# Clean-up of the scratch carving helper and of the layout of several chained statements in the four-layer GNN kernel

A Trainium2 kernel in raw Bass, reviewed for correctness before it was run.

## The reference

~~~python
import numpy as np
import jax
import jax.numpy as jnp
def _softmax(x, axis=-1):
    return jax.nn.softmax(x, axis=axis)
def _gelu(x):
    return jax.nn.gelu(x, approximate=True)
def _silu(x):
    return jax.nn.silu(x)
def _sigmoid(x):
    return jax.nn.sigmoid(x)
def _layernorm(x, axis=-1, eps=1e-05):
    m = jnp.mean(x, axis=axis, keepdims=True)
    v = jnp.var(x, axis=axis, keepdims=True)
    return (x - m) / jnp.sqrt(v + eps)
def _scatter_add(tgt, idx, src, axis=0):
    return tgt.at[idx].add(src)
def _segment_sum(src, seg, n):
    return jax.ops.segment_sum(src, seg, n)
kernel_name = 'mk_gnn_preln_d4_gnn_r32_7c934a'
def setup_inputs(seed: int=0):
    np.random.seed(seed)
    _w = jnp.asarray
    def _rec_inputs():
        import jax
        import jax.numpy as jnp
        _gk = jax.random.key(seed)
        x = -0.000202 + 1 * jax.random.normal(jax.random.fold_in(_gk, 1), (3125, 64), jnp.float32)
        _s = jax.random.randint(jax.random.fold_in(_gk, 2), (25000,), 0, 3125, jnp.int32)
        _d = jax.random.randint(jax.random.fold_in(_gk, 3), (25000,), 0, 3125, jnp.int32)
        _loop = jnp.arange(3125, dtype=jnp.int32)
        src = jnp.concatenate([_s, _d, _loop])
        dst = jnp.concatenate([_d, _s, _loop])
        _o = jnp.argsort(dst, stable=True)
        src = src[_o]
        dst = dst[_o]
        edge_attr_32 = 0.000196303 + 1.00016 * jax.random.normal(jax.random.fold_in(_gk, 12), (53125, 32), jnp.float32)
        return (x, src, dst, edge_attr_32)
    x, src, dst, edge_attr_32 = _rec_inputs()
    def _L0_gnn_setup():
        import jax, jax.numpy as jnp
        import numpy as np
        N_NODES = 3125
        N_EDGES = 50000
        D = 64
        def _sage_layer(h, src, dst, W_self, W_neigh, b, n_nodes):
            msg = h[src]
            agg = jax.ops.segment_sum(msg, dst, num_segments=n_nodes)
            deg = jax.ops.segment_sum(jnp.ones((src.shape[0], 1), h.dtype), dst, num_segments=n_nodes)
            h_neigh = agg / jnp.maximum(deg, 1.0)
            return h @ W_self + h_neigh @ W_neigh + b
        key = jax.random.key(seed)
        ks = jax.random.split(key, 9)
        x = jax.random.normal(ks[0], (N_NODES, D), dtype=jnp.float32)
        src = jax.random.randint(ks[1], (N_EDGES,), 0, N_NODES, dtype=jnp.int64)
        dst = jax.random.randint(ks[2], (N_EDGES,), 0, N_NODES, dtype=jnp.int64)
        s = 1.0 / np.sqrt(D)
        W_self1 = jax.random.normal(ks[3], (D, D), dtype=jnp.float32) * s
        W_neigh1 = jax.random.normal(ks[4], (D, D), dtype=jnp.float32) * s
        b1 = jnp.zeros((D,), dtype=jnp.float32)
        W_self2 = jax.random.normal(ks[5], (D, D), dtype=jnp.float32) * s
        W_neigh2 = jax.random.normal(ks[6], (D, D), dtype=jnp.float32) * s
        b2 = jnp.zeros((D,), dtype=jnp.float32)
        return {'x': x, 'src': src, 'dst': dst, 'W_self1': W_self1, 'W_neigh1': W_neigh1, 'b1': b1, 'W_self2': W_self2, 'W_neigh2': W_neigh2, 'b2': b2}
    _L0_gnn_all = _L0_gnn_setup()
    _L0_gnn_in = {k: v for k, v in _L0_gnn_all.items() if k in ('W_self1', 'W_neigh1', 'b1', 'W_self2', 'W_neigh2', 'b2')}
    del _L0_gnn_all
    def _L1_gnn_setup():
        import jax, jax.numpy as jnp
        import numpy as np
        N_NODES = 3125
        N_EDGES = 50000
        D_IN = 64
        D_HID = 64
        key = jax.random.key(seed)
        k_x, k_e, k_wl, k_wr, k_b = jax.random.split(key, 5)
        x = jax.random.normal(k_x, (N_NODES, D_IN), dtype=jnp.float32)
        edge_index = jax.random.randint(k_e, (2, N_EDGES), 0, N_NODES, dtype=jnp.int64)
        scale = 1.0 / np.sqrt(D_IN)
        W_l = jax.random.uniform(k_wl, (D_IN, D_HID), jnp.float32, -scale, scale)
        W_r = jax.random.uniform(k_wr, (D_IN, D_HID), jnp.float32, -scale, scale)
        b = jax.random.uniform(k_b, (D_HID,), jnp.float32, -scale, scale)
        return {'x': x, 'edge_index': edge_index, 'W_l': W_l, 'W_r': W_r, 'b': b}
    _L1_gnn_all = _L1_gnn_setup()
    _L1_gnn_in = {k: v for k, v in _L1_gnn_all.items() if k in ('W_l', 'W_r', 'b')}
    del _L1_gnn_all
    def _L2_gnn_setup():
        import jax, jax.numpy as jnp
        import numpy as np
        EPS = 0.001
        def _cheb_edge_weights(edge_index, n_nodes):
            row, col = (edge_index[0], edge_index[1])
            mask = (row != col).astype(jnp.float32)
            deg = jax.ops.segment_sum(mask, row, num_segments=n_nodes)
            dinv = jnp.where(deg > 0, jax.lax.rsqrt(jnp.maximum(deg, 1.0)), 0.0)
            return -dinv[row] * dinv[col] * mask
        def _instance_norm(x, gamma, beta):
            m = jnp.mean(x)
            v = jnp.mean(jnp.square(x - m))
            return (x - m) * jax.lax.rsqrt(v + EPS) * gamma + beta
        key = jax.random.key(seed)
        ks = jax.random.split(key, 4)
        N, E, C, D = (50000, 25000, 64, 3)
        x = jax.random.normal(ks[0], (N, C), jnp.float32)
        edge_index = jax.random.randint(ks[1], (2, E), 0, N, jnp.int32)
        W0 = jax.random.normal(ks[2], (D, C, C), jnp.float32) * 0.05
        W1 = jax.random.normal(ks[3], (D, C, C), jnp.float32) * 0.05
        b = jnp.zeros((D, C), jnp.float32)
        gamma = jnp.ones((D,), jnp.float32)
        beta = jnp.zeros((D,), jnp.float32)
        return {'x': x, 'edge_index': edge_index, 'W0': W0, 'W1': W1, 'b': b, 'gamma': gamma, 'beta': beta}
    _L2_gnn_all = _L2_gnn_setup()
    _L2_gnn_in = {k: v for k, v in _L2_gnn_all.items() if k in ('W0', 'W1', 'b', 'gamma', 'beta')}
    del _L2_gnn_all
    def _L3_gnn_setup():
        import jax, jax.numpy as jnp
        import numpy as np
        N, D, E, ED, L = (3125, 64, 25000, 32, 5)
        LN_EPS = 1e-05
        def _leaky(x):
            return jax.nn.leaky_relu(x, negative_slope=0.1)
        key = jax.random.key(seed)
        ks = jax.random.split(key, 16)
        s = 0.05
        return {'x': jax.random.normal(ks[0], (N, D), dtype=jnp.float32), 'edge_index': jax.random.randint(ks[1], (2, E), 0, N, dtype=jnp.int64), 'edge_attr': jax.random.normal(ks[2], (E, ED), dtype=jnp.float32), 'W1': jax.random.normal(ks[3], (L, D, 2 * D), dtype=jnp.float32) * s, 'b1': jnp.zeros((L, 2 * D), dtype=jnp.float32), 'W2': jax.random.normal(ks[4], (L, 2 * D, D), dtype=jnp.float32) * s, 'b2': jnp.zeros((L, D), dtype=jnp.float32), 'We1': jax.random.normal(ks[5], (L, ED, D), dtype=jnp.float32) * s, 'be1': jnp.zeros((L, D), dtype=jnp.float32), 'We2': jax.random.normal(ks[6], (L, D, D), dtype=jnp.float32) * s, 'be2': jnp.zeros((L, D), dtype=jnp.float32), 'res_w': jnp.ones((L,), dtype=jnp.float32), 'dot_scale': jnp.ones((L,), dtype=jnp.float32), 'ln_g': jnp.ones((L, D), dtype=jnp.float32), 'ln_b': jnp.zeros((L, D), dtype=jnp.float32)}
    _L3_gnn_all = _L3_gnn_setup()
    _L3_gnn_in = {k: v for k, v in _L3_gnn_all.items() if k in ('W1', 'b1', 'W2', 'b2', 'We1', 'be1', 'We2', 'be2', 'res_w', 'dot_scale', 'ln_g', 'ln_b')}
    del _L3_gnn_all
    return {'x': x, 'src': src, 'dst': dst, 'edge_attr_32': edge_attr_32, 'L0_gnn_W_self1': _L0_gnn_in['W_self1'], 'L0_gnn_W_neigh1': _L0_gnn_in['W_neigh1'], 'L0_gnn_b1': _L0_gnn_in['b1'], 'L0_gnn_W_self2': _L0_gnn_in['W_self2'], 'L0_gnn_W_neigh2': _L0_gnn_in['W_neigh2'], 'L0_gnn_b2': _L0_gnn_in['b2'], 'L1_gnn_W_l': _L1_gnn_in['W_l'], 'L1_gnn_W_r': _L1_gnn_in['W_r'], 'L1_gnn_b': _L1_gnn_in['b'], 'L2_gnn_W0': _L2_gnn_in['W0'], 'L2_gnn_W1': _L2_gnn_in['W1'], 'L2_gnn_b': _L2_gnn_in['b'], 'L2_gnn_gamma': _L2_gnn_in['gamma'], 'L2_gnn_beta': _L2_gnn_in['beta'], 'L3_gnn_W1': _L3_gnn_in['W1'], 'L3_gnn_b1': _L3_gnn_in['b1'], 'L3_gnn_W2': _L3_gnn_in['W2'], 'L3_gnn_b2': _L3_gnn_in['b2'], 'L3_gnn_We1': _L3_gnn_in['We1'], 'L3_gnn_be1': _L3_gnn_in['be1'], 'L3_gnn_We2': _L3_gnn_in['We2'], 'L3_gnn_be2': _L3_gnn_in['be2'], 'L3_gnn_res_w': _L3_gnn_in['res_w'], 'L3_gnn_dot_scale': _L3_gnn_in['dot_scale'], 'L3_gnn_ln_g': _L3_gnn_in['ln_g'], 'L3_gnn_ln_b': _L3_gnn_in['ln_b']}
def reference(x, src, dst, edge_attr_32, L0_gnn_W_self1, L0_gnn_W_neigh1, L0_gnn_b1, L0_gnn_W_self2, L0_gnn_W_neigh2, L0_gnn_b2, L1_gnn_W_l, L1_gnn_W_r, L1_gnn_b, L2_gnn_W0, L2_gnn_W1, L2_gnn_b, L2_gnn_gamma, L2_gnn_beta, L3_gnn_W1, L3_gnn_b1, L3_gnn_W2, L3_gnn_b2, L3_gnn_We1, L3_gnn_be1, L3_gnn_We2, L3_gnn_be2, L3_gnn_res_w, L3_gnn_dot_scale, L3_gnn_ln_g, L3_gnn_ln_b):
    import jax
    import jax.numpy as jnp
    def _L0_gnn_ref(x, src, dst, W_self1, W_neigh1, b1, W_self2, W_neigh2, b2):
        import jax, jax.numpy as jnp
        import numpy as np
        N_NODES = 3125
        N_EDGES = 50000
        D = 64
        def _sage_layer(h, src, dst, W_self, W_neigh, b, n_nodes):
            msg = h[src]
            agg = jax.ops.segment_sum(msg, dst, num_segments=n_nodes)
            deg = jax.ops.segment_sum(jnp.ones((src.shape[0], 1), h.dtype), dst, num_segments=n_nodes)
            h_neigh = agg / jnp.maximum(deg, 1.0)
            return h @ W_self + h_neigh @ W_neigh + b
        n = x.shape[0]
        h = _sage_layer(x, src, dst, W_self1, W_neigh1, b1, n)
        h = _sage_layer(h, src, dst, W_self2, W_neigh2, b2, n)
        return h
    def _L1_gnn_ref(x, edge_index, W_l, W_r, b):
        import jax, jax.numpy as jnp
        import numpy as np
        N_NODES = 3125
        N_EDGES = 50000
        D_IN = 64
        D_HID = 64
        src = edge_index[0]
        dst = edge_index[1]
        n = x.shape[0]
        msg = x[src]
        s = jax.ops.segment_sum(msg, dst, num_segments=n)
        cnt = jax.ops.segment_sum(jnp.ones((src.shape[0],), x.dtype), dst, num_segments=n)
        agg = s / jnp.maximum(cnt, 1.0)[:, None]
        out = agg @ W_l + x @ W_r + b
        return jax.nn.relu(out)
    def _L2_gnn_ref(x, edge_index, W0, W1, b, gamma, beta):
        import jax, jax.numpy as jnp
        import numpy as np
        EPS = 0.001
        def _cheb_edge_weights(edge_index, n_nodes):
            row, col = (edge_index[0], edge_index[1])
            mask = (row != col).astype(jnp.float32)
            deg = jax.ops.segment_sum(mask, row, num_segments=n_nodes)
            dinv = jnp.where(deg > 0, jax.lax.rsqrt(jnp.maximum(deg, 1.0)), 0.0)
            return -dinv[row] * dinv[col] * mask
        def _instance_norm(x, gamma, beta):
            m = jnp.mean(x)
            v = jnp.mean(jnp.square(x - m))
            return (x - m) * jax.lax.rsqrt(v + EPS) * gamma + beta
        n = x.shape[0]
        row, col = (edge_index[0], edge_index[1])
        w = _cheb_edge_weights(edge_index, n)
        depth = W0.shape[0]
        x1 = None
        for i in range(depth):
            Tx1 = jax.ops.segment_sum(w[:, None] * x[row], col, num_segments=n)
            x = x @ W0[i].T + Tx1 @ W1[i].T + b[i]
            x = _instance_norm(x, gamma[i], beta[i])
            if i == 0:
                x1 = x
            elif i < depth - 1:
                x = jax.nn.relu(x)
        return jax.nn.relu((x + x1) / 2)
    def _L3_gnn_ref(x, edge_index, edge_attr, W1, b1, W2, b2, We1, be1, We2, be2, res_w, dot_scale, ln_g, ln_b):
        import jax, jax.numpy as jnp
        import numpy as np
        N, D, E, ED, L = (3125, 64, 25000, 32, 5)
        LN_EPS = 1e-05
        def _leaky(x):
            return jax.nn.leaky_relu(x, negative_slope=0.1)
        src, dst = (edge_index[0], edge_index[1])
        n = x.shape[0]
        for l in range(W1.shape[0]):
            h = _leaky(x @ W1[l] + b1[l]) @ W2[l] + b2[l]
            e = _leaky(edge_attr @ We1[l] + be1[l]) @ We2[l] + be2[l]
            msg = h[src] * e * dot_scale[l]
            agg = jax.ops.segment_sum(msg, dst, num_segments=n)
            out = x + agg * res_w[l]
            mu = jnp.mean(out, axis=-1, keepdims=True)
            var = jnp.mean(jnp.square(out - mu), axis=-1, keepdims=True)
            x = (out - mu) * jax.lax.rsqrt(var + LN_EPS) * ln_g[l] + ln_b[l]
        return x
    edge_index = jnp.stack([src, dst])
    h = jnp.maximum(_layernorm(x, axis=-1), 0.0)
    x = x + _L0_gnn_ref(h, src, dst, L0_gnn_W_self1, L0_gnn_W_neigh1, L0_gnn_b1, L0_gnn_W_self2, L0_gnn_W_neigh2, L0_gnn_b2)
    h = jnp.maximum(_layernorm(x, axis=-1), 0.0)
    x = x + _L1_gnn_ref(h, edge_index, L1_gnn_W_l, L1_gnn_W_r, L1_gnn_b)
    h = jnp.maximum(_layernorm(x, axis=-1), 0.0)
    x = x + _L2_gnn_ref(h, edge_index, L2_gnn_W0, L2_gnn_W1, L2_gnn_b, L2_gnn_gamma, L2_gnn_beta)
    h = jnp.maximum(_layernorm(x, axis=-1), 0.0)
    x = x + _L3_gnn_ref(h, edge_index, edge_attr_32, L3_gnn_W1, L3_gnn_b1, L3_gnn_W2, L3_gnn_b2, L3_gnn_We1, L3_gnn_be1, L3_gnn_We2, L3_gnn_be2, L3_gnn_res_w, L3_gnn_dot_scale, L3_gnn_ln_g, L3_gnn_ln_b)
    return x
_drawn_inputs = setup_inputs
def setup_inputs(seed=0):
    import zlib
    import numpy as np
    out = dict(_drawn_inputs(seed))
    spreads = {'L0_gnn_b1': (0.0, 0.1),
     'L0_gnn_b2': (0.0, 0.1),
     'L2_gnn_b': (0.0, 0.1),
     'L2_gnn_gamma': (1.0, 0.2),
     'L2_gnn_beta': (0.0, 0.355),
     'L3_gnn_b1': (0.0, 0.1),
     'L3_gnn_b2': (0.0, 0.1),
     'L3_gnn_be1': (0.0, 0.1),
     'L3_gnn_be2': (0.0, 0.1),
     'L3_gnn_res_w': (1.0, 0.2),
     'L3_gnn_dot_scale': (1.0, 0.2),
     'L3_gnn_ln_g': (1.0, 0.2),
     'L3_gnn_ln_b': (0.0, 0.1)}
    factors = {}
    for name, (base, spread) in spreads.items():
        noise = np.random.default_rng([zlib.crc32(name.encode()), seed]).standard_normal(out[name].shape)
        drawn = base * np.exp(spread * noise) if base else spread * noise
        out[name] = jnp.asarray(drawn.astype(out[name].dtype))
    for name, factor in factors.items():
        out[name] = (out[name] * factor).astype(out[name].dtype)
    return out
~~~

## The kernel before

This version passed the check below.

Parts that the change does not touch are left out, as marked.

~~~python
import concourse.bass as bass
from concourse import mybir
from contextlib import ExitStack
NODES, D, EDGES, ED, LAYERS = 3125, 64, 53125, 32, 5
P = 128
NB = -(-NODES // P)
NPAD = NB * P
TILES = -(-EDGES // P)
EPAD = TILES * P
QUAD = 4
QUADS = TILES // QUAD
SLOTS = 4
ROUNDS = QUADS // SLOTS
BANK = 512
STAGES = 2 + 1 + 3 + LAYERS
LAST_BLOCK = NODES - (NB - 1) * P
ROWS = TILES // 4
PAIRS = (NB + 1) // 2
MASKS = 2 * PAIRS
DENSE = STAGES - LAYERS
SPAN = 12
KEYS = NB * SPAN
ACOLS = NODES + SPAN - 1
PW = 3 * D + 2
OUTS = 8
HALF = (NB + 1) // 2
HALVES = (slice(0, HALF), slice(HALF, NB))
CHUNKS = ((0, 8), (8, 16), (16, NB))
COUNTED = 6
EARLY = 16
UNITS = -(-NB // QUAD)
ZEROED = 5
SHARE = 8
assert TILES % (QUAD * SLOTS) == 0
def gnn_program(nc, x, src_t, dst_t, dst_r, attr_t, w_self1, w_neigh1, b_1, w_self2, w_neigh2, b_2,
                w_l, w_r, b_m, w0_t, w1_t, b_c, gamma, beta, w1, b1_t, w2, b2, we1, be1_t, we2, be2,
                res_w, dot_scale, ln_g, ln_b, ln_g_t, ln_b_t, out):
    f32, i32, bf16 = mybir.dt.float32, mybir.dt.int32, mybir.dt.bfloat16
    ALU, ACT, AX = mybir.AluOpType, mybir.ActivationFunctionType, mybir.AxisListType
    ctx = ExitStack()
    with ctx:
        def sb(name, shape, dt=f32):
            return ctx.enter_context(nc.sbuf_tensor(name, shape, dt))
        def sem(name):
            return ctx.enter_context(nc.semaphore(name))
        def bc(ap, axis, n):
            a = ap.unsqueeze(axis)
            shape = list(a.shape)
            shape[axis] = n
            return a.to_broadcast(shape)
        table = nc.dram_tensor("table", (NPAD, D), f32, kind="Internal").ap()
        saved_tables = nc.dram_tensor("saved_tables", (P, 5 * TILES), f32, kind="Internal").ap()
        tile_range = nc.dram_tensor("tile_range", (2, TILES), f32, kind="Internal").ap()
        adj = sb("adj", [P, NB, ACOLS], bf16)
        flat = adj[:, :, :].rearrange("p c n -> p (c n)")
        taken = [0]
        def carve(shape, dt=f32, at=None):
            size = 1
            for n in shape[1:]:
                size *= n
            if at is not None:
                taken[0] = at
            halves = size * (1 if dt == bf16 else 2)
            lo = taken[0]
            taken[0] = lo + halves + halves % 2
            assert taken[0] <= NB * ACOLS, "adj's memory is full"
            t = flat[0:shape[0], lo:lo + halves]
            if dt != bf16:
                t = t.bitcast(dt)
            names = "abcd"[:len(shape) - 1]
            if len(names) > 1:
                t = t.rearrange(f"p ({' '.join(names)}) -> p {' '.join(names)}", **dict(zip(names, shape[1:])))
            return t
        tables = carve([P, 5, TILES])
        idx_all = tables[:, 0, :].bitcast(i32)
        window_at = tables[:, 1, :].bitcast(i32)
        dst_lo = tables[:, 2, :]
        near = tables[:, 3:5, :].rearrange("p w t -> p t w")
        rows = carve([P, SLOTS, QUAD, D])
        onehot = carve([P, 2, QUAD, P])
        masked = carve([P, 2, QUAD, 2, D])
        msg = carve([P, 2, QUAD, 2, D])
        attr = carve([P, SLOTS, QUAD * P])[0:ED]
        act_e = carve([P, 2, QUAD * P])
        XT = carve([P, NPAD])
        hid_z = carve([P, 2, BANK])
        hid = carve([P, QUAD, BANK])
        S0 = carve([P, NB, D])
        rows_buf = S0.rearrange("p b d -> p (b d)")
        H = carve([P, NB, D])
        W1 = carve([P, LAYERS, 2, 2 * D])
        B1 = carve([P, LAYERS])
        W2 = carve([P, LAYERS, D])
        B2 = carve([P, LAYERS, D])
        WE1 = carve([P, LAYERS, 2, D])[0:ED]
        BE1 = carve([P, LAYERS])
        WE2 = carve([P, LAYERS, 2, D])
        BE2 = carve([P, LAYERS, D])
        BE2r = carve([P, LAYERS, D])
        BE2p = carve([P, 3, LAYERS, D], bf16)
        BE2s = carve([P, LAYERS, D], bf16)
        RW = carve([P, LAYERS])
        DS = carve([P, LAYERS])
        LGT = carve([P, LAYERS])
        LBT = carve([P, LAYERS])
        LG = carve([P, LAYERS, D])
        LB = carve([P, LAYERS, D])
        onehot_src = carve([P, 2, QUAD, P])
        hot_hi = carve([P, 2, 2, QUAD, MASKS])
        set_up_from = taken[0]
        dst_hi = carve([P, TILES])
        src_lo = carve([P, TILES])
        out_hi = carve([P, TILES])
        cmp = carve([P, TILES])
        masks = carve([P, TILES, MASKS])
        taken[0] -= 2 * TILES * MASKS
        src_i = carve([P, TILES], i32)
        dst_i = carve([P, TILES], i32)
# ... lines 119 to 128 left out
        first_block = carve([P, TILES])
        bank_of = carve([P, TILES])
        window_f = carve([P, TILES])
        spread = carve([P, 4])
        early_zero = [c for c in range(NB) if c * ACOLS >= 10 * TILES and (c + 1) * ACOLS <= set_up_from]
        late_zero = [c for c in range(NB) if c not in early_zero][::-1]
        not_loop = sb("not_loop", [P, TILES])
        spread_i = sb("spread_i", [P, 1], i32)
        iota_lo = sb("iota_lo", [P, P])
        iota_hi = sb("iota_hi", [P, MASKS])
        idx_slot = sb("idx_slot", [P, SLOTS * QUAD], i32)
        low_slot = sb("low_slot", [P, SLOTS * QUAD])
        X = sb("X", [P, NB, D])
        X1 = sb("X1", [P, NB, D])
        cat = sb("cat", [P, NB, 2 * D])
        turned_rows = sb("turned_rows", [P, 2, BANK])
        parts = sb("parts", [P, NB, PW], bf16)
        stat = sb("stat", [P, 8, NB])
        real = sb("real", [P, NB])
        rdeg = sb("rdeg", [P, NB])
        dinv = sb("dinv", [P, NB])
        ndinv = sb("ndinv", [P, NB])
        ident = sb("ident", [P, P])
        ones = sb("ones", [P, P])
        part = sb("part", [P, 8])
        outs = sb("outs", [P, NB])
        loops = sb("loops", [P, NB])
        eps5 = sb("eps5", [P, 1])
        eps3 = sb("eps3", [P, 1])
        zero = sb("zero", [P, 1])
        pick = sb("pick", [P, P], bf16)
        Wp = sb("Wp", [P, 6, D])
        Bp = sb("Bp", [P, 6, D])
        gam = sb("gam", [P, 3])
        bet = sb("bet", [P, 3])
        iota_key = sb("iota_key", [P, KEYS], mybir.dt.float16)
        iota_low = sb("iota_low", [P, P], mybir.dt.float16)
        all_but_last = flat[:, 0:(NB - 1) * (ACOLS + P)].rearrange("p (c n) -> p c n", n=ACOLS + P)[:, :, 0:P]
        loops_diagonal = X1[:, :, :].rearrange("p b d -> p (b d)").bitcast(bf16).rearrange("p (c n) -> p c n", n=P)
        diagonals = ((loops_diagonal[:, 0:NB - 1, :], all_but_last),
                     (loops_diagonal[:, NB - 1:NB, 0:ACOLS - (NB - 1) * P], adj[:, NB - 1:NB, (NB - 1) * P:ACOLS]))
        both = X1[:, :, :].rearrange("p b d -> p (b d)").bitcast(bf16)
        hot_key = both[:, 0:4 * KEYS].rearrange("p (s k) -> p s k", s=4)
        counts = both[:, 4 * KEYS:8 * KEYS].rearrange("p (s k) -> p s k", s=4)
        hot_low = turned_rows[:, :, :].rearrange("p a b -> p (a b)").bitcast(bf16).rearrange("p (s k) -> p s k", k=P)
        edge_keys = parts[:, :, :].rearrange("p b d -> p (b d)")[:, 0:6 * TILES].bitcast(f32)            .rearrange("p (k t) -> p k t", k=3)
        key = edge_keys[:, 0, :]
        src_low = edge_keys[:, 1, :]
        first_i = edge_keys[:, 2, :].bitcast(i32)
        agg_ps = ctx.enter_context(nc.psum_tensor("agg_ps", [P, 4 * BANK], f32))
        z_ps = ctx.enter_context(nc.psum_tensor("z_ps", [P, 2, BANK], f32))
        e_ps = ctx.enter_context(nc.psum_tensor("e_ps", [P, 2, BANK], f32))
        edges_in = sem("edges_in")
        loaded = sem("loaded")
        range_out = sem("range_out")
        range_in = sem("range_in")
        consts = sem("consts")
        flag_ready = sem("flag_ready")
        dve = sem("dve")
        hist_hot = sem("hist_hot")
        hist_done = sem("hist_done")
        early_due = sem("early_due")
        table_due = sem("table_due")
        table_in = sem("table_in")
        idx_in = [sem(f"idx_in{j}") for j in range(SLOTS)]
        idx_seen = sem("idx_seen")
        gathered = [sem(f"gathered{j}") for j in range(SLOTS)]
        masked_ready = sem("masked_ready")
        hot_ready = sem("hot_ready")
        msg_ready = sem("msg_ready")
        scattered = sem("scattered")
        cleared = sem("cleared")
        attr_in = [sem(f"attr_in{j}") for j in range(SLOTS)]
        z_ready = sem("z_ready")
        acted = sem("acted")
        e_ready = sem("e_ready")
        node_in = sem("node_in")
        turned = sem("turned")
        xt_ready = sem("xt_ready")
        square_in = sem("square_in")
        squared = sem("squared")
        power_in = sem("power_in")
        power_rooted = sem("power_rooted")
        rows_in = sem("rows_in")
        rows_turned = sem("rows_turned")
        rows_copied = sem("rows_copied")
        hid_ps_ready = sem("hid_ps_ready")
        hid_z_ready = sem("hid_z_ready")
        hid_ready = sem("hid_ready")
        rows_projected = sem("rows_projected")
        projected = sem("projected")
# ... lines 220 to 232 left out
        counted = sem("counted")
        counts_ready = sem("counts_ready")
        added = sem("added")
        diagonal_ready = sem("diagonal_ready")
# ... lines 237 to 244 left out
        cat_turned = sem("cat_turned")
        cat_copied = sem("cat_copied")
        cat_out = sem("cat_out")
        cat_taken = sem("cat_taken")
# ... lines 249 to 251 left out
        NQ = -(-NB // QUAD)
# ... lines 253 to 280 left out
        ALL_IN = 16 * (len(weights) + len(nodes))
        block = ctx.enter_context(nc.Block())
        def wait(eng, semaphore, value):
            if not isinstance(value, int) or value > 0:
                eng.wait_ge(semaphore, value)
        def rounds(eng, body, peel, end=ROUNDS):
# ... lines 287 to 353 left out
        def _(pool):
# ... lines 355 to 366 left out
            nc.gpsimd.iota(iota_low[:, :], [[1, P]], base=0, channel_multiplier=0,
                           allow_small_or_imprecise_dtypes=True).then_inc(consts, 1)
            nc.gpsimd.iota(iota_key[:, :], [[1, KEYS]], base=0, channel_multiplier=0,
                           allow_small_or_imprecise_dtypes=True).then_inc(consts, 1)
            pool.wait_ge(consts, 12)
# ... lines 372 to 378 left out
            def program(wide):
                if wide == 1:
# ... lines 381 to 396 left out
                    pool.wait_ge(nb_ready, 3 * NQ)
                    for of, at in diagonals:
                        nc.gpsimd.tensor_tensor(at, at, of, ALU.add).then_inc(loops_off, 1)
                for s in range(STAGES - (DENSE if wide == 1 else 0)):
                    pool.wait_ge(table_in, 32 * (s + 1))
                    def gathers(i):
                        for j in range(SLOTS):
# ... lines 404 to 406 left out
                            for k in range(QUAD):
                                at = j * QUAD + k
                                nc.gpsimd.indirect_dma_start(
                                    out=rows[:, j, k, :], out_offset=None, in_=table,
                                    in_offset=bass.IndirectOffsetOnAxis(ap=idx_slot[:, at:at + 1], axis=0),
                                ).then_inc(gathered[j], 16)
                    rounds(pool, gathers, s == 0)
            branch(pool, program)
        @block.scalar
        def _(act):
            def program(wide):
                def copy_turned(k):
                    for g in range(NQ):
                        b0, n = dims(g)
                        act.wait_ge(turned, NQ * k + g + 1)
                        nc.scalar.activation(XT[:, b0 * P:(b0 + n) * P], z_ps[:, g % 2, 0:n * P], ACT.Copy)\
                          .then_inc(xt_ready, 1)
                roots = [0]
# ... lines 425 to 444 left out
                def copy_rows(l, k):
                    _, n = dims(2 * k)
                    high = P if n > 1 else D
                    to, of = XT[0:high, k * BANK:k * BANK + n * P], z_ps[0:high, k % 2, 0:n * P]
                    act.wait_ge(rows_turned, (UNITS + 1) // 2 * l + k + 1)
                    if l == 0:
                        nc.scalar.activation(to, of, ACT.Copy).then_inc(rows_copied, 1)
                    else:
                        nc.scalar.activation(to, of, ACT.Identity, bias=LBT[0:high, l - 1:l],
# ... lines 454 to 467 left out
                        act.wait_ge(power_in, len(CHUNKS) * k + c + 1)
                        nc.scalar.activation(stat[:, 1, b0:b1], stat[:, 1, b0:b1], ACT.Sqrt, bias=eps5[:, :],
                                             scale=1.0 / D).then_inc(power_rooted, 1)
                    square(0)
                    root_of(0)
                    square(1)
                    if k < LAYERS:
                        copy_rows(k, 0)
                    root_of(1)
                    square(2)
                    if 0 < k < LAYERS:
                        bias_hidden(k, 0)
                    root_of(2)
                    if k == 0:
                        bias_hidden(k, 0)
                for l in range(LAYERS):
                    norm_rows(l)
                    for u in range(1, UNITS):
                        if u % 2 == 0:
                            copy_rows(l, u // 2)
                        bias_hidden(l, u)
                    def activate(i):
                        for j in range(SLOTS):
                            act.wait_ge(z_ready, i * SLOTS + (QUADS * l + j + 1))
                            wait(act, e_ready, i * SLOTS + (QUADS * l + j - 1))
                            nc.scalar.activation(act_e[:, j % 2, :], z_ps[:, j % 2, :], ACT.Relu,
                                                 bias=BE1[:, l:l + 1]).then_inc(acted, 1)
                    rounds(act, activate, l == 0)
                norm_rows(LAYERS)
            zero_bias = zero
            def zero_block(c):
                nc.scalar.activation(adj[:, c, :].bitcast(f32), zero[:, 0:1].to_broadcast([P, ACOLS // 2]), ACT.Copy)\
                  .then_inc(adj_zero, 1)
            act.wait_ge(consts, 12)
            for c in early_zero:
                zero_block(c)
            def dense_blocks():
                for c in late_zero[ZEROED:]:
                    if c * ACOLS < 10 * TILES:
                        act.wait_ge(kept, 16)
                    zero_block(c)
                def copy_counts(i):
                    for j in range(SLOTS):
                        act.wait_ge(counted, i * SLOTS + (j + 1))
                        wait(act, added, i * SLOTS + (j - SLOTS + 1))
                        nc.scalar.activation(counts[:, j, :], agg_ps[:, j * BANK:j * BANK + KEYS], ACT.Copy)                          .then_inc(counts_ready, 1)
                rounds(act, copy_counts, True, TILES // SLOTS)
                taken_roots = [0]
                def root(t, eps):
                    taken_roots[0] += 1
                    act.wait_ge(dense_root_in, taken_roots[0])
                    nc.scalar.activation(t, t, ACT.Sqrt, bias=eps[:, :]).then_inc(dense_rooted, 1)
                def copy_cat(s, g):
                    _, n = dims(g)
                    act.wait_ge(cat_turned, NQ * s + g + 1)
                    wait(act, cat_out, NQ * s + max(0, g - 1))
                    nc.scalar.activation(turned_rows[:, g % 2, 0:n * P], z_ps[:, g % 2, 0:n * P], ACT.Copy)                      .then_inc(cat_copied, 1)
                splits = [0]
                def split(scaled):
                    first = splits[0] * 6
                    splits[0] += 1
                    for k in range(3):
                        for h, b in enumerate(HALVES):
                            act.wait_ge(rest_in, first + 2 * k + h + 1)
                            of = cat[:, b, D:2 * D] if scaled or k else cat[:, b, 0:D]
                            nc.scalar.activation(parts[:, b, k * D:(k + 1) * D], of, ACT.Copy)\
                              .then_inc(parts_ready if k == 2 else cast, 1)
                root(stat[:, 1, :], eps5)
                split(False)
                for s in range(DENSE):
                    for it in range(1, NQ + 2):
                        if s == 2 and it == COUNTED:
                            root(stat[:, 6, :], zero)
                        if it <= NQ:
                            copy_cat(s, it - 1)
                        if s in (1, 2) and it >= 2 and it != NQ:
                            root(stat[:, 1, 0:dims(it - 2)[1] + (QUAD if it > NQ else 0)], eps5)
                    if s >= 3:
                        root(part[:, 4:5], eps3)
                    if s < DENSE - 1:
                        split(s >= 2)
            branch(act, program)
        @block.tensor
        def _(pe):
            def program(wide):
                def gathered_degrees():
                    with pe.Fori(0, QUADS // 2) as i:
                        for j in range(2):
                            pe.wait_ge(hist_hot, i * 2 + (j + 1))
                            for k in range(QUAD):
                                nc.tensor.matmul(z_ps[:, 0, 0:MASKS], onehot[:, j, k, :], hot_hi[:, j, 0, k, :],
                                                 start=False, stop=True, skip_group_check=True)
                                last = nc.tensor.matmul(z_ps[:, 1, 0:MASKS], onehot_src[:, j, k, :],
                                                        hot_hi[:, j, 1, k, :],
                                                        start=False, stop=True, skip_group_check=True)
                            last.then_inc(hist_done, 1)
                def count_edges(i):
                    ring = SLOTS * QUAD
                    for j in range(ring):
                        if j % SHARE == SHARE - 1:
                            pe.wait_ge(key_ready, i * ring + (j + 1))
                        else:
                            pe.wait_ge(low_ready, i * (ring - ring // SHARE) + (j - j // SHARE + 1))
                        pe.wait_ge(key_ready, i * ring + (j + 1))
                        wait(pe, counts_ready, i * ring + (j - SLOTS + 1))
                        nc.tensor.matmul(agg_ps[:, j % SLOTS * BANK:j % SLOTS * BANK + KEYS], hot_low[:, j, :],
                                         hot_key[:, j % 4, :], start=True, stop=True).then_inc(counted, 1)
                def dense_stage(s):
                    for g in range(NQ + 2):
                        if g < NQ:
                            b0, n = dims(g)
                            wait(pe, nb_taken, s * NQ + max(0, g - 1))
                            for b in range(n):
                                lo = (b0 + b) * P
                                m = min(P, ACOLS - lo)
                                for c in range(NB):
                                    if g == 0 and b == 0 and c in (0, HALF):
                                        pe.wait_ge(parts_ready, s * 2 + (1 if c == 0 else 2))
                                    at = g % 2 * 2 * BANK + b * (BANK // 2)
                                    last = nc.tensor.matmul(agg_ps[0:m, at:at + PW], adj[:, c, lo:lo + m],
                                                            parts[:, c, :], start=c == 0, stop=c == NB - 1)
                            last.then_inc(nb_ready, 1)
                        if 1 <= g <= NQ:
                            b0, n = dims(g - 1)
                            pe.wait_ge(cat_ready, s * NQ + g)
                            wait(pe, cat_copied, s * NQ + max(0, g - 2))
                            for b in range(n):
                                last = nc.tensor.transpose(z_ps[:, (g - 1) % 2, b * P:(b + 1) * P], cat[:, b0 + b, :],
                                                           ident[:, :])
                            last.then_inc(cat_turned, 1)
                        if g >= 2:
                            _, n = dims(g - 2)
                            pe.wait_ge(cat_copied, s * NQ + (g - 1))
                            wait(pe, cat_taken, s * NQ + max(0, g - 3))
                            for b in range(n):
                                last = nc.tensor.matmul(e_ps[:, g % 2, b * D:(b + 1) * D],
                                                        turned_rows[:, g % 2, b * P:(b + 1) * P], weight_of(s),
                                                        start=True, stop=True)
                            last.then_inc(cat_out, 1)
                def weight_of(s):
                    return Wp[:, bass.ds(s, 1), :].rearrange("p a d -> p (a d)")
                def mean_sums(first):
                    for r in range(2):
                        pe.wait_ge(sum_in, first + (r + 1))
                        nc.tensor.matmul(z_ps[:, 0, 0:1], ones[:, :], part[:, r:r + 1], start=True, stop=True)\
                          .then_inc(summed, 1)
                def turn(k, rows_of, width):
                    pe.wait_ge(node_in, k + 1)
                    for g in range(NQ):
# ... lines 617 to 619 left out
                        for b in range(n):
                            last = nc.tensor.transpose(z_ps[0:width, g % 2, b * P:(b + 1) * P],
                                                       rows_of(b0 + b), ident[:, :])
                        last.then_inc(turned, 1)
                def scatter(s, i, j, at, source, ready, before):
                    pe.wait_ge(hot_ready, i * SLOTS + (QUADS * s + j + 1))
                    if wide == 1:
                        pe.wait_ge(ready, i * SLOTS + (before + j + 1))
                        for k in range(QUAD):
                            last = nc.tensor.matmul(agg_ps[:, bass.ds(at[j * QUAD + k], 2 * D)],
                                                    onehot[:, j % 2, k, :], source[:, j % 2, k, :, :],
                                                    start=False, stop=True, skip_group_check=True)
                        last.then_inc(scattered, 1)
                    else:
                        for w in range(wide):
                            pe.wait_ge(ready, i * (SLOTS * wide) + (wide * (before + j) + w + 1))
                            for k in range(QUAD):
                                last = nc.tensor.matmul(agg_ps[:, w * 2 * D:(w + 1) * 2 * D],
                                                        onehot[:, j % 2, k, :],
                                                        source[:, (j * wide + w) % 2, k, :, :],
                                                        start=False, stop=True, skip_group_check=True)
                            last.then_inc(scattered, 1)
                def windows(i):
                    if wide > 1:
                        return None
                    _, at = nc.values_load_multi_w_load_instructions(
                        window_at[0:1, bass.ds(i * SLOTS * QUAD, SLOTS * QUAD)], engines=[pe.engine],
                        min_val=0, max_val=4 * BANK - 2 * D, bass_reorder=False,
                        skip_runtime_bounds_check_because="it comes from a block, and no block lies further")
                    return at
                def project(k, lhs, weight, ready):
                    for g in range(NQ):
                        b0, n = dims(g)
                        ready(g)
                        for b in range(n):
                            last = nc.tensor.matmul(agg_ps[:, (b0 + b) * D:(b0 + b + 1) * D],
                                                    lhs(g, b), weight, start=False, stop=True, skip_group_check=True)
                    last.then_inc(projected, 1)
                def gathered_stages():
                    for s in range(DENSE):
                        pe.wait_ge(cleared, 2 * s + 1)
                        with pe.Fori(0, ROUNDS) as i:
                            at = windows(i)
                            for j in range(SLOTS):
                                scatter(s, i, j, at, masked, masked_ready, QUADS * s)
                        turn(s, lambda b: cat[:, b, :], P)
                        pe.wait_ge(cleared, 2 * s + 2)
# ... lines 667 to 683 left out
                for l in range(LAYERS):
                    s = s0 + l
                    def turn_rows(k):
                        wait(pe, rows_copied, (UNITS + 1) // 2 * l + k - 1)
                        pe.wait_ge(rows_in, len(CHUNKS) * l + min(k + 1, len(CHUNKS)))
                        for b in range(8 * k, min(8 * k + 8, NB), 2):
                            width = min(2, NB - b) * D
                            last = nc.tensor.transpose(z_ps[0:width, k % 2, (b // 2 - 4 * k) * P:(b // 2 - 4 * k + 1) * P],
                                                       rows_buf[:, b * D:b * D + width], ident[:, :])
                        last.then_inc(rows_turned, 1)
                    def hidden(u):
# ... lines 695 to 699 left out
                        nc.tensor.matmul(e_ps[:, u % 2, 0:n * P], W1[0:high, l, u % 2, :],
                                         XT[0:high, k * BANK:k * BANK + n * P], start=True, stop=True)\
                          .then_inc(hid_ps_ready, 1)
                    def rows_out(u):
                        _, n = dims(u)
                        pe.wait_ge(hid_ready, UNITS * l + u + 1)
                        for k in range(n):
                            b = 8 * (u // 2) + u % 2 + 2 * k
                            last = nc.tensor.matmul(agg_ps[:, b * D:(b + 1) * D], hid[:, u % QUAD, k * P:(k + 1) * P],
                                                    W2[:, l, :], start=True, stop=True)
                        if u % 2 == 1 or u == UNITS - 1:
# ... lines 711 to 724 left out
                    def first_product(i, j):
                        i, j = i + j // SLOTS, j % SLOTS
                        pe.wait_ge(attr_in[j], 16 * (ROUNDS * l + i + 1))
                        wait(pe, acted, i * SLOTS + (base + j - 1))
                        nc.tensor.matmul(z_ps[:, j % 2, :], WE1[:, l, :, :], attr[:, j, :], start=True, stop=True)\
                          .then_inc(z_ready, 1)
                    def second_product(i, j):
# ... lines 732 to 744 left out
                    def products(i):
                        at = windows(i)
                        for j in range(SLOTS):
                            first_product(i, j + 2)
                            second_product(i, j + 1)
                            scatter(s, i, j, at, msg, msg_ready, base)
                    rounds(pe, products, l == 0, ROUNDS - 1)
                    at = windows(ROUNDS - 1)
                    for j in range(SLOTS):
                        if j + 2 < SLOTS:
                            first_product(ROUNDS - 1, j + 2)
                        if j + 1 < SLOTS:
                            second_product(ROUNDS - 1, j + 1)
                        scatter(s, ROUNDS - 1, j, at, msg, msg_ready, base)
            branch(pe, program)
        @block.vector
        def _(v):
# ... lines 762 to 766 left out
            V = nc.vector
            link(V.memset(agg_ps[:, :], 0.0))
            link(V.memset(z_ps[:, :, :], 0.0))
            link(V.memset(part[:, :], 0.0))
            v.wait_ge(edges_in, 16 * len(edge_ends))
# ... lines 772 to 814 left out
            def program(wide):
# ... lines 816 to 851 left out
                def gathered_degrees():
# ... lines 853 to 866 left out
                    v.wait_ge(hist_done, QUADS)
                    link(V.tensor_scalar(stat[:, 0, :], z_ps[:, 0, 0:NB], 1.0, None, ALU.max))
                    link(V.reciprocal(rdeg[:, :], stat[:, 0, :]))
                    out_degrees(z_ps[:, 1, 0:NB])
                def count_edges():
                    ring, ahead = SLOTS * QUAD, 3
# ... lines 873 to 885 left out
                    def tiles(i, last=False):
                        _, first = nc.values_load_multi_w_load_instructions(
                            first_i[0:1, bass.ds(i * ring, ring)], engines=[v.engine], min_val=0, max_val=NODES - 1,
                            bass_reorder=False,
                            skip_runtime_bounds_check_because="the narrow program's tiles begin at real nodes")
                        for j in range(ring):
                            if not last or j + ahead < ring:
                                wait(v, counted, i * ring + (j + ahead - 3))
                                hot_keys(i, j + ahead)
                            if j % 2 == 0:
                                v.wait_ge(counts_ready, i * ring + (j + 2))
                            wait(v, added, i * ring + j)
                            to = adj[:, :, bass.ds(first[j], SPAN)]
                            V.tensor_tensor(to, to, counts[:, j % SLOTS, :].rearrange("p (c n) -> p c n", n=SPAN),
                                            ALU.add).then_inc(added, 1)
                    rounds(v, tiles, True, ROUNDS - 1)
# ... lines 902 to 906 left out
                def norm(to, of, centred, relu, last=None):
                    n = to.shape[1]
                    mean, power = stat[:, 0, 0:n], stat[:, 1, 0:n]
                    link(V.tensor_reduce(mean, of, AX.X, ALU.add))
# ... lines 911 to 918 left out
                    ins = V.tensor_tensor(to, centred, per_node(power), ALU.mult)
                    give(ins, last) if last is not None else link(ins)
                own, neighbours = cat[:, :, 0:D], cat[:, :, D:2 * D]
                splits = [0]
                def split(scaled):
# ... lines 924 to 931 left out
                    for k in range(2):
                        for h, b in enumerate(HALVES):
                            of = neighbours if scaled or k else own
                            v.wait_ge(rest_in, first + 2 * k + h + 1)
                            v.wait_ge(cast, (first // 3 * 2) + 2 * k + h + 1)
                            V.tensor_tensor(neighbours[:, b, :], of[:, b, :], parts[:, b, k * D:(k + 1) * D],
                                            ALU.subtract).then_inc(rest_in, 1)
                def dense_stages():
                    link(V.memset(parts[:, :, 3 * D:PW], 1.0))
                    norm(own, X[:, :, :], neighbours, True)
                    split(False)
                    for at, of in diagonals:
                        link(V.scalar_tensor_tensor(at, of, -1.0, bc(ident[:, :], 1, NB)[:, 0:at.shape[1], 0:at.shape[2]],
                                                    ALU.mult, ALU.mult))
                    link(V.tensor_reduce(loops[:, 0:NB - 1], loops_diagonal[:, 0:NB - 1, :], AX.X, ALU.add))
# ... lines 947 to 974 left out
                def neighbours_sum(s, g):
                    b0, n = dims(g)
                    b = slice(b0, b0 + n)
                    at = g % 2 * 2 * BANK
                    sums = agg_ps[:, at:at + n * (BANK // 2)].rearrange("p (b w) -> p b w", w=BANK // 2)
                    v.wait_ge(nb_ready, NQ * s + g + 1)
                    if s == 0:
# ... lines 982 to 1008 left out
                def norm_all(i, to, scratch):
                    give(V.tensor_reduce(part[:, 0:1], stat[:, 2, :], AX.X, ALU.add), sum_in)
                    v.wait_ge(summed, 2 * i + 1)
                    link(V.tensor_scalar(part[:, 2:3], z_ps[:, 0, 0:1], 1.0 / (NODES * D), None, ALU.mult))
                    link(V.tensor_scalar(to, to, part[:, 2:3], None, ALU.subtract))
                    link(V.tensor_tensor(to[:, NB - 1:NB, :], to[:, NB - 1:NB, :], per_node(real[:, NB - 1:NB]), ALU.mult))
# ... lines 1015 to 1017 left out
                    v.wait_ge(summed, 2 * i + 2)
                    root(V.tensor_scalar(part[:, 4:5], z_ps[:, 0, 0:1], 1.0 / (NODES * D), None, ALU.mult))
                    link(V.reciprocal(part[:, 3:4], part[:, 4:5]))
                    link(V.tensor_tensor(part[:, 3:4], part[:, 3:4], gam[:, i:i + 1], ALU.mult))
                    link(V.tensor_scalar(to, to, part[:, 3:4], bet[:, i:i + 1], ALU.mult, ALU.add))
                def agg_view():
                    if wide > 1:
                        return [(0, NB, agg_ps[:, 0:NB * D].rearrange("p (b d) -> p b d", d=D))]
                    got = []
                    for k in range(4):
                        n = min(7, NB - 7 * k)
                        got.append((7 * k, n, agg_ps[:, k * BANK:k * BANK + n * D].rearrange("p (b d) -> p b d", d=D)))
                    return got
                def edges(s, l):
                    def quads(i):
                        for j in range(SLOTS):
# ... lines 1034 to 1038 left out
                            for w in range(wide):
                                at = (j * wide + w) % 2
                                units = i * (SLOTS * wide)
                                u = wide * (QUADS * s + j) + w
# ... lines 1043 to 1215 left out
_OUTS = [((3125, 64), "float32")]
def kernel(**inputs):
# ... lines 1218 to 1242 left out
    for name, v in arrays.items():
        arrays[name] = v = np.ascontiguousarray(v)
        args.append(nc.dram_tensor(name, v.shape, mb.dt.from_np(v.dtype), kind="ExternalInput").ap())
    for i, (shape, dtype) in enumerate(_OUTS):
        args.append(nc.dram_tensor(f"out_{i}", shape, mb.dt.from_np(np.dtype(dtype)), kind="ExternalOutput").ap())
# ... lines 1248 to 1251 left out
~~~

## The change

The change tidies the source without altering the program it builds. The helper that carves scratch tensors out of `adj`'s memory loses its optional start offset, so every carve continues from the running cursor `taken[0]`. Three chained calls that stood on one over-long line are wrapped with a backslash: the `edge_keys` view and the two ScalarE copies that signal `counts_ready` and `cat_copied`. The instruction streams, addresses and semaphore counts are meant to stay the same.

~~~diff
--- before.py
+++ after.py
@@ -53,14 +53,12 @@
         tile_range = nc.dram_tensor("tile_range", (2, TILES), f32, kind="Internal").ap()
         adj = sb("adj", [P, NB, ACOLS], bf16)
         flat = adj[:, :, :].rearrange("p c n -> p (c n)")
         taken = [0]
-        def carve(shape, dt=f32, at=None):
+        def carve(shape, dt=f32):
             size = 1
             for n in shape[1:]:
                 size *= n
-            if at is not None:
-                taken[0] = at
             halves = size * (1 if dt == bf16 else 2)
             lo = taken[0]
             taken[0] = lo + halves + halves % 2
             assert taken[0] <= NB * ACOLS, "adj's memory is full"
@@ -170,9 +168,10 @@
         both = X1[:, :, :].rearrange("p b d -> p (b d)").bitcast(bf16)
         hot_key = both[:, 0:4 * KEYS].rearrange("p (s k) -> p s k", s=4)
         counts = both[:, 4 * KEYS:8 * KEYS].rearrange("p (s k) -> p s k", s=4)
         hot_low = turned_rows[:, :, :].rearrange("p a b -> p (a b)").bitcast(bf16).rearrange("p (s k) -> p s k", k=P)
-        edge_keys = parts[:, :, :].rearrange("p b d -> p (b d)")[:, 0:6 * TILES].bitcast(f32)            .rearrange("p (k t) -> p k t", k=3)
+        edge_keys = parts[:, :, :].rearrange("p b d -> p (b d)")[:, 0:6 * TILES].bitcast(f32)\
+            .rearrange("p (k t) -> p k t", k=3)
         key = edge_keys[:, 0, :]
         src_low = edge_keys[:, 1, :]
         first_i = edge_keys[:, 2, :].bitcast(i32)
         agg_ps = ctx.enter_context(nc.psum_tensor("agg_ps", [P, 4 * BANK], f32))
@@ -509,9 +508,10 @@
                 def copy_counts(i):
                     for j in range(SLOTS):
                         act.wait_ge(counted, i * SLOTS + (j + 1))
                         wait(act, added, i * SLOTS + (j - SLOTS + 1))
-                        nc.scalar.activation(counts[:, j, :], agg_ps[:, j * BANK:j * BANK + KEYS], ACT.Copy)                          .then_inc(counts_ready, 1)
+                        nc.scalar.activation(counts[:, j, :], agg_ps[:, j * BANK:j * BANK + KEYS], ACT.Copy)\
+                          .then_inc(counts_ready, 1)
                 rounds(act, copy_counts, True, TILES // SLOTS)
                 taken_roots = [0]
                 def root(t, eps):
                     taken_roots[0] += 1
@@ -520,9 +520,10 @@
                 def copy_cat(s, g):
                     _, n = dims(g)
                     act.wait_ge(cat_turned, NQ * s + g + 1)
                     wait(act, cat_out, NQ * s + max(0, g - 1))
-                    nc.scalar.activation(turned_rows[:, g % 2, 0:n * P], z_ps[:, g % 2, 0:n * P], ACT.Copy)                      .then_inc(cat_copied, 1)
+                    nc.scalar.activation(turned_rows[:, g % 2, 0:n * P], z_ps[:, g % 2, 0:n * P], ACT.Copy)\
+                          .then_inc(cat_copied, 1)
                 splits = [0]
                 def split(scaled):
                     first = splits[0] * 6
                     splits[0] += 1
~~~

## The check

The check is the build for the chip, then a run in the instruction-level simulator with its race detector on. The run must end, and the outputs must be finite and agree with the reference within bounds. The ways it can end:

A. it passes
B. a data race: two accesses to the same memory (SBUF, PSUM or DRAM) that nothing orders, a PSUM bank conflict among them
C. a semaphore race: a wait that different increments can meet, or an increment or clear that is not ordered with a wait and can change what the wait sees
D. deadlock or hang: instructions wait on each other for ever, whether the build finds the cycle, the simulator stops, or the run times out
E. NaN or inf turns up in an output or on the way
F. wrong values: finite, but they differ from the reference by more than the check allows
G. a read of memory that was never written or still holds another tile's data, or an access out of bounds
H. the build refuses the kernel: no space, an operand or instruction that the hardware rules do not allow, or a check of the builder such as low-precision accumulation
I. the chip stops the program with an error

## The review, before the run

The change touches four places. The question is whether any of them alters an address, an instruction or a semaphore increment.

**The carving helper (least trusted).** `def carve(shape, dt=f32)` drops `at=None` and the reset `taken[0] = at`. A remaining call with `at=` would raise a TypeError while the program is built. Every visible call passes only a shape and sometimes `i32` or `bf16`, positionally. The one visible place that overlays memory moves the cursor by hand: `taken[0] -= 2 * TILES * MASKS`. With that idiom in use, `at` looks like a leftover. The ten lines left out before `first_block = carve([P, TILES])` are the only likely spot for a hidden use. They follow the manual rewind and probably continue the same run of carves.

**Addresses, worked out.**
- TILES is 416, NB 25, ACOLS 3136 and MASKS 26, so the arena holds 78400 halves.
- From `tables` (4160 halves) to `hot_hi`, the cursor reaches `set_up_from` = 50620.
- `dst_hi`, `src_lo`, `out_hi` and `cmp` add 3328, giving 53948.
- `masks` adds 21632, giving 75580, which is below 78400, so the assert holds.
- The rewind is 2·416·26 = 21632, exactly the size of `masks`. It returns to 53948, and the later set-up arrays overlay `masks` as before.
- `early_zero` is c = 2..15, since (15+1)·3136 = 50176 ≤ 50620. `late_zero` holds the other 11 blocks. Blocks 0 and 1, which overlap the 4160 halves of `tables`, still wait on `kept`.

With no caller passing `at`, the removed branch never ran, so all of these offsets are unchanged.

**`edge_keys` view.** `.bitcast(f32)\` followed by `.rearrange("p (k t) -> p k t", k=3)` is the same expression. It takes 6·416 = 2496 halves of the 25·194 = 4850 in `parts`. The bitcast gives 1248 words, which split into three rows of 416. `key`, `src_low` and `first_i` keep their places.

**`copy_counts`.** The `.then_inc(counts_ready, 1)` is still chained to the activation. There is one increment per tile: 4 per trip over `TILES // SLOTS` = 104 trips makes 416. PE waits for `i * ring + (j - SLOTS + 1)`, so it overwrites an `agg_ps` bank only after the copy four tiles earlier. ScalarE waits on `added` for `i * SLOTS + (j - SLOTS + 1)` before it reuses a `counts` slot. VectorE waits for `counts_ready` at `j + 2` on even j, which covers the pair it adds. None of these values moved. KEYS = 300 columns fit a 512-word bank.

**`copy_cat`.** `.then_inc(cat_copied, 1)` is still attached to the activation, giving NQ = 7 increments per dense stage. PE waits `s * NQ + (g - 1)` before reading `turned_rows`. Before transposing into `z_ps` half `(g - 1) % 2` again, it waits `s * NQ + max(0, g - 2)`. The `cat_out` wait still guards the rewrite of `turned_rows`. The deeper indentation of the continuation line has no meaning inside one logical line.

**Syntax.** Each backslash ends its line and the next line begins with a dot. The same style already stands elsewhere, for example after `ACT.Copy)\` in `copy_turned`.

**Aliases.** `both` needs 8·300 = 2400 of 3200 halves. `hot_low` is 2048 halves, or 16 slots of 128. `loops_diagonal` is 25·128 = 3200. No view is resized.

**Safe because unchanged.** PSUM accumulation flags, bank sharing, gather queues, uninitialised reads and numerics all come from untouched code. The version before, which passed, had the same instructions and ordering, so there is no new race, hang or value difference to find.

The only open point is a hidden keyword call to `carve`, and the manual cursor rewind argues against one.

Chances: A 0.95, B 0.01, C 0.005, D 0.005, E 0.002, F 0.005, G 0.003, H 0.018, I 0.002.

Forecast: A

## The result

The version passed the check.

## Which parts matter

Each of these was run through the same check:

- the change without its part at lines 57 to 57 (from `def carve(shape, dt=f32, at=None):`) of the kernel before: passed the check
- the change without its part at lines 513 to 513 (from `nc.scalar.activation(counts[:, j, :], agg_ps[:, j * BANK:j * BANK + KE`) of the kernel before: passed the check
- the change without its part at lines 524 to 524 (from `nc.scalar.activation(turned_rows[:, g % 2, 0:n * P], z_ps[:, g % 2, 0:`) of the kernel before: passed the check

## Why

The version passes because the change removes an option that no call uses and re-wraps three statements whose tokens stay the same. The kernel before passed the same check. Apart from the deleted reset `taken[0] = at`, the lines that decide addresses and order are the same in both versions.

**The carving helper.** `def carve(shape, dt=f32):` no longer takes `at`. Python would refuse a call with `at=` by a TypeError while the program is built, before any instruction runs. The version was built and passed, so no call that was reached passes `at`. This also settles the calls in the lines left out among the carves. The run that kept the old signature line passed too.

With `at` never given, `lo = taken[0]` was always the running cursor. The arithmetic bears this out:
- `set_up_from` is 50620 halves of an arena of NB·ACOLS = 25·3136 = 78400.
- Four tables of 832 halves bring the cursor to 53948, and `masks` brings it to 75580.
- `taken[0] -= 2 * TILES * MASKS` takes back 2·416·26 = 21632, the exact size of `masks`.

That rewind is where a small slip would tell. Without it, `src_i`, `dst_i` and `first_block` alone would reach 78076. `bank_of`, or a left-out carve before it, would then pass 78400 and trip the assert "adj's memory is full", unless a left-out line rewinds (not run).

**The counts copy.** The increment `.then_inc(counts_ready, 1)` is still chained to the activation that reads the `agg_ps` bank. Two engines depend on it:
- PE waits `counts_ready` for `i * ring + (j - SLOTS + 1)`. Before tile j it therefore has the copies up to tile j − 4, the last user of the same bank.
- VectorE waits for `i * ring + (j + 2)` on even j, so both tiles of the pair are in `counts`.

If the wrap had lost the increment, VectorE would wait at its first tile for a 2 that would not come (not run). If only the backslash had been lost, the next line would begin with a dot and Python would refuse the file (not run).

**The turned-rows copy.** `.then_inc(cat_copied, 1)` is also still chained, seven times per dense stage.
- At group g, PE reads `turned_rows[:, g % 2, ...]` after `cat_copied` reaches `s * NQ + (g - 1)`, that is, after copies 0 to g − 2.
- It rewrites `z_ps` half `(g - 1) % 2` after copies 0 to g − 3, the last of which read that half.
- ScalarE rewrites a `turned_rows` half only after `cat_out` covers the product two groups back.

The extra indentation of the continuation line means nothing inside one logical line. Runs that put back the old one-line form of either copy passed as well, so the two layouts are interchangeable under this check.

**The key view.** `edge_keys` keeps its slice `0:6 * TILES`, its bitcast and its `k=3` split. It takes 2496 of the 4850 halves in `parts`, as three rows of 416 words. No separate run put this line back; the run of the whole change covers it.

**Not settled.** No run compares the two built programs instruction by instruction. That they are equal follows from reading. The runs also do not say which of the branches chosen by `wide` the check's inputs executed.

## On a chip

The change gives a chip nothing new to do, because by the code the instructions, addresses and semaphore increments are those of the kernel before. No chip run is shown for either version. The Trainium skill's page on PSUM asks that the increment sit on the engine instruction that does the work, and both re-wrapped copies keep that.

## The review in hindsight

The forecast was right. The deciding step was to treat the removed parameter as the one real risk and to look for a caller. The review noted that the only visible overlay moves the cursor by hand with `taken[0] -= 2 * TILES * MASKS`, and that every visible call passes shape and dtype alone. It then checked that each `.then_inc` was still chained to its activation. It followed the waits on `counts_ready` and `cat_copied` with counted values, and noted the one on `cat_out` without a count.

It also named what a surviving `at=` call would do, a TypeError during the build, and kept a small chance on H for the left-out lines. The passing build closed that point. There is no real flaw in the reasoning.

## What to carry to other kernels

When a helper loses an optional argument, search for every caller that passes it and see how the remaining code gets the same effect, as the manual cursor rewind does here. When chained statements are re-wrapped, check that each semaphore increment still hangs on the instruction whose work it signals. The Trainium skill's page on PSUM makes that attachment a matter of correctness.
